# A change to a kernel

A Trainium2 kernel in raw Bass. Each change is traced through the code before it is run; then its result is given, and at the end why.

## The inputs

From the reference program:

~~~python
kernel_name = 'mk_gnn_preln_d2_gnn_r32_e559c8'
~~~

The reference program's inputs, by name, type and shape:

~~~text
x: float32 [512, 1024]
src: int32 [8192]
dst: int32 [8192]
edge_weight: float32 [8192]
L0_gnn_W_hh: float32 [2048, 1024]
L0_gnn_b_hh: float32 [1024]
L0_gnn_W_oo: float32 [2048, 1024]
L0_gnn_b_oo: float32 [1024]
L0_gnn_W_ho: float32 [2048, 1024]
L0_gnn_b_ho: float32 [1024]
L0_gnn_W_a: float32 [1024, 1]
L0_gnn_b_a: float32 [1]
L0_gnn_W_hn: float32 [2048, 1024]
L0_gnn_b_hn: float32 [1024]
L0_gnn_W_on: float32 [2048, 1024]
L0_gnn_b_on: float32 [1024]
L1_gnn_W: float32 [1024, 1024]
L1_gnn_b: float32 [1024]
~~~

## The kernel

This version passes the check below. Parts that the changes do not touch are left out, as marked.

~~~python
from contextlib import ExitStack
import concourse.bass as bass
from concourse import mybir
from concourse.alu_op_type import AluOpType as ALU
ACT = mybir.ActivationFunctionType
AX = mybir.AxisListType
F32, F32R, BF16, F16 = mybir.dt.float32, mybir.dt.float32r, mybir.dt.bfloat16, mybir.dt.float16
F8, U8, I32 = mybir.dt.float8e4, mybir.dt.uint8, mybir.dt.int32
P = 128
EPS = 1e-5
TINY = 1e-30
BIG = float(2 ** 20)
MARK = 64.0
# ... lines 14 to 19 stand in the diff
    runs.append((T - first, TILE_OO, first - TILE_OO))
    runs.append((T - TILE_OO, TILE_HH, TILE_OO - TILE_HH))
    runs.append((T - TILE_HH, 0, TILE_HH))
    return runs
class Step:
    def __init__(self, eng, sem):
        self.eng, self.sem, self.n = eng, sem, 0
    def __call__(self, ins):
        self.n += 1
        ins.then_inc(self.sem, 1)
        self.eng.wait_ge(self.sem, self.n)
def build(nc, x, src, dst, edge_w, W_hh, b_hh, W_oo, b_oo, W_ho, b_ho, W_a, b_a, W_hn, b_hn, W_on, b_on,
          W_1, b_1, out):
    N, D = x.shape
    E = src.shape[0]
    B, K, T = N // P, D // P, E // P
    H = D // 2
    CT = 8
    NC = T // CT
    CE = CT * P
    RUNS = tile_order(T)
    TE = T - TILE_HH
    kind_of = lambda i: 0 if i < T - TILE_OO else 1
    kinds = [(W_ho, b_ho), (W_oo, b_oo)]
    UNITS = 2 * len(kinds)
    C_TOP = K * UNITS
    C_HH = C_TOP + 2 * K
    C_BOT = C_HH + 2 * K
# ... lines 48 to 53 stand in the diff
        elif C_HH <= c < C_BOT:
            w, row = W_hh, (c - C_HH) * P
        elif c < C_L1:
            bottom = c >= C_BOT
            q, k = (c - (C_BOT if bottom else C_TOP)) // K, c % K
            w, row = (W_hn if bool(q) != bottom else W_on), bottom * D + k * P
        else:
            w, row = W_1, (c - C_L1) * P
        return w[row:row + P, :]
    with ExitStack() as ctx:
        place = [(nc.sbuf_base + 31) // 32 * 32]
        size = {F32: 4, F32R: 4, I32: 4, BF16: 2, F16: 2, U8: 1}
        def sb(name, shape, dt, over=None):
            n = size[dt]
            for d in shape[1:]:
                n *= d
            at = place[0] if over is None else over
            t = nc.alloc_sbuf_tensor_at(name, shape, dt, offset=at)
            if over is None:
                place[0] += (n + 31) // 32 * 32
                assert place[0] <= nc.sbuf_usable_end, (name, place[0])
            return t, at
        def sem(name):
            return ctx.enter_context(nc.semaphore(name))
        banks = ctx.enter_context(nc.psum_tensor("banks", [P, 8 * H], F32))
        bank = [banks[:, i * H:(i + 1) * H] for i in range(8)]
        xf, at = sb("xf", [P, B, D], F32)
        STAGE = 8
        stage, _ = sb("stage", [P, STAGE, H], F32, over=at)
        fT_hi, _ = sb("fT_hi", [P, K, N], F32R)
        fT_lo, _ = sb("fT_lo", [P, K, N], F32R)
        SLOTS = 4
        w_raw, at = sb("w_raw", [P, SLOTS, D], F32)
        out_stage, _ = sb("out_stage", [P, 8, H], F32, over=at)
        w_hi, at = sb("w_hi", [P, 4, D], F32R)
        w_lo, _ = sb("w_lo", [P, 4, D], F32R)
        RING = 4
        pair_size = 2 * (3 + 1) * N * 2
        pick_dst = [sb(f"pick_dst{r}", [P, 2, 3, N], BF16, over=at + r * pair_size)[0] for r in range(RING)]
        pick_src = [sb(f"pick_src{r}", [P, 2, N], BF16, over=at + r * pair_size + 2 * 3 * N * 2)[0]
                    for r in range(RING)]
        member, at = sb("member", [P, B, E], U8)
        hn_hi, _ = sb("hn_hi", [P, B, D], F32R, over=at)
# ... lines 97 to 108 stand in the diff
        masked, _ = sb("masked", [P, CE], U8)
        lift, at = sb("lift", [P, CE], F32)
        tally, _ = sb("tally", [P, E // 2], U8, over=at)
        ids_row, _ = sb("ids_row", [T, 2, P], I32, over=at)
        ids_rowf, _ = sb("ids_rowf", [T, 3, P], F32, over=at + 2 * P * 4)
        e_part, at_e = sb("e_part", [P, 3, T], F32)
        pair_row, _ = sb("pair_row", [1, 3, T // 2], F32, over=at_e)
        nibble, _ = sb("nibble", [1, T // 8, 4], F32, over=at_e + 3 * T // 2 * 4)
        ident, _ = sb("ident", [P, P], F32)
        node_no, _ = sb("node_no", [P, N], F16)
# ... lines 119 to 124 stand in the diff
        tile_lo, _ = sb("tile_lo", [T, 2], F32)
        pair_word, _ = sb("pair_word", [1, T // 8], I32)
        w_col, at = sb("w_col", [P, T, 4], BF16)
        part16, _ = sb("part16", [P, T], BF16)
        rest, _ = sb("rest", [P, T], F32, over=at)
        at_w = at
# ... lines 131 to 136 stand in the diff
        ba_rep, _ = sb("ba_rep", [P, 1], F32)
        ones_f, _ = sb("ones_f", [P, 1], F32)
        nhalf, _ = sb("nhalf", [P, B], F32)
        stats, _ = sb("stats", [P, B, 2, 6], F32)
        mv, _ = sb("mv", [P, B, 2], F32)
        veps, _ = sb("veps", [P, B], F32)
        rstd, _ = sb("rstd", [P, B], F32)
        count, _ = sb("count", [P, B, 2], F32)
        cmax, _ = sb("cmax", [P, B, NC], F32)
        deg_in, _ = sb("deg_in", [P, B], F32)
        deg_out, _ = sb("deg_out", [P, B], F32)
        wsum, _ = sb("wsum", [P, B], F32)
        w_out, _ = sb("w_out", [P, B], F32)
        f_dst, _ = sb("f_dst", [P, B], F32)
        f_src, _ = sb("f_src", [P, B], F32)
        rden, _ = sb("rden", [P, B], F32)
        mx, _ = sb("mx", [P, B], F32)
        mrest, _ = sb("mrest", [P, B], F32)
        mpart, _ = sb("mpart", [P, B, 3], BF16)
        table = [[nc.dram_tensor(f"table{k}{s}", [N, D], F32, kind="Internal").ap() for s in range(2)]
                 for k in range(3)]
        h_row = nc.dram_tensor("h_row", [N, D], F32, kind="Internal").ap()
        lift_row = nc.dram_tensor("lift_row", [NC, CT, P], F32, kind="Internal").ap()
        h_out = sem("h_out"); hh_in = [[sem(f"hh_in{side}{r}") for r in range(TILE_HH)] for side in range(2)]; hhT_ready = sem("hhT_ready"); hh_hi_done = sem("hh_hi_done"); hh_lo_done = sem("hh_lo_done"); hh_logits = sem("hh_logits"); h_back = sem("h_back")
        words_ready = sem("words_ready"); x_in = [sem(f"x_in{b}") for b in range(B)]
        ids_in = sem("ids_in"); wa_in = sem("wa_in")
        dst_in = [sem(f"dst_in{s}") for s in range(REPS)]
        bias_in = [sem(f"bias_in{s}") for s in range(2)]
        w_in = [sem(f"w_in{s}") for s in range(SLOTS)]
        stored = [sem(f"stored{s}") for s in range(STAGE)]
        row_in = [sem(f"row_in{s}") for s in range(ROWS)]
        hi_done = sem("hi_done"); lo_done = sem("lo_done"); chunk_used = sem("chunk_used")
        bank_done = sem("bank_done"); evac = sem("evac")
# ... lines 170 to 173 left out
        fT_hi_done = sem("fT_hi_done"); fT_lo_done = sem("fT_lo_done")
        member_done = sem("member_done"); count_done = sem("count_done"); edge_done = sem("edge_done")
# ... lines 176 to 181 left out
        hn_hi_done = sem("hn_hi_done"); hn_lo_done = sem("hn_lo_done")
        z_done = sem("z_done"); x_again = sem("x_again")
        x2_step = sem("x2_step"); t_ready = sem("t_ready"); out_ready = sem("out_ready")
# ... lines 185 to 193 stand in the diff
                else:
                    eng.wait_ge(bank_done, before + max(j, 1))
            elif unit == TOP:
                if j in (1, 7):
                    eng.wait_ge(chunk_used, first + (2 * K if j == 1 else K))
                else:
                    eng.wait_ge(bank_done, before + (j - 1 if j > 1 else 6))
            elif j == (3 if unit == HH else 7):
# ... lines 202 to 223 stand in the diff
        def send_lift(eng, c):
            eng.wait_ge(lift_ready, c + 1)
            for a in range(0, P, 32):
                eng.dma_start(lift_row[c, :, a:a + 32], liftT[a:a + CT, c % 2, :]).then_inc(lift_out, 16)
        def fetch_lift(eng, c):
            eng.wait_ge(lift_out, 16 * 4 * (c + 1))
            eng.wait_ge(count_done, 2 * B)
            if c >= 1:
                eng.wait_ge(max_done, B * c)
            eng.dma_start(lift[:, :], lift_row[c].rearrange("t p -> (t p)").partition_broadcast(P)).then_inc(lift_in, 16)
        block = ctx.enter_context(nc.Block())
        AB = ((0, 0), (0, 1), (1, 0))
        fT, wS, hn, adjT = (fT_hi, fT_lo), (w_hi, w_lo), (hn_hi, hn_lo), (adjT_hi, adjT_lo)
        @block.sync
        def _(sp):
            for b in range(B):
                sp.dma_start(xf[:, b, :], x[b * P:(b + 1) * P, :]).then_inc(x_in[b], 16)
            for a, arr in enumerate((src, dst, edge_w)):
                tgt = ids_row[:, a, :] if a < 2 else ids_rowf[:, a, :]
                for i0, t0, n in RUNS:
                    sp.dma_start(tgt[i0:i0 + n], arr[t0 * P:(t0 + n) * P].rearrange("(t p) -> t p", p=P)).then_inc(ids_in, 16)
# ... lines 245 to 251 stand in the diff
            for c in range(SLOTS):
                load(c)
            sp.dma_start(wa_rep[:, :], W_a.rearrange("d o -> (d o)").partition_broadcast(P)).then_inc(wa_in, 16)
            sp.dma_start(ba_rep[:, :], b_a.partition_broadcast(P)).then_inc(wa_in, 16)
            load_bias(0, b_ho)
# ... lines 257 to 273 stand in the diff
                load(c)
            sp.wait_ge(evac, 8 * UNITS + 8)
            load_bias(4, b_hh)
            for c in range(C_HH + LEAD, C_BOT + SLOTS):
                load(c)
            for c in range(SP_LIFT, NC):
                send_lift(sp, c)
                fetch_lift(sp, c)
            sp.wait_ge(me_done, 1)
            load_bias(5, b_1)
            sp.dma_start(hf[:, :, :], h_row.rearrange("(b p) d -> p b d", p=P)).then_inc(h_back, 16)
            sp.wait_ge(hn_lo_done, B)
            for c in range(C_BOT + SLOTS, C_BOT + K):
                load(c)
            for b in range(B):
                sp.dma_start(hf[:, b, :], x[b * P:(b + 1) * P, :]).then_inc(x_again, 16)
            for c in range(C_BOT + K, C_END):
                load(c)
            for j in range(8):
                m, n = j // 2, j % 2
                sp.wait_ge(out_ready, j + 1)
                sp.dma_start(out[m * P:(m + 1) * P, n * H:(n + 1) * H], out_stage[:, j, :]).then_inc(out_stored, 16)
            sp.wait_ge(out_stored, 16 * 8)
        @block.gpsimd
        def _(pool):
# ... lines 299 to 301 left out
            pool.iota(node_id[:, :], [[P, B]], base=0, channel_multiplier=1,
# ... lines 303 to 307 left out
            pool.affine_select(out=ident[:, :], in_=ident[:, :], compare_op=ALU.not_equal, fill=1.0, base=0,
                               pattern=[[-1, P]], channel_multiplier=1).then_inc(consts, 1)
            pool.wait_ge(consts, 6)
            def power(n, dst_t, src_t, ready, done):
                pool.wait_ge(ready, n)
# ... lines 313 to 341 stand in the diff
                pool.wait_ge(adj_done, T // 2 + pair - (RING - 1))
                t = 2 * pair
                pool.tensor_scalar(pick_src[pair % RING][:, 0, :], node_no[:, :], ids_f[:, 0, t:t + 1], None,
# ... lines 345 to 348 left out
        def _(act):
            def dst_rep_load(c):
                i0 = c * CT
                for p0, t0, n in RUNS:
                    a, z = max(i0, p0), min(i0 + CT, p0 + n)
                    if a < z:
                        t = t0 + a - p0
                        act.dma_start(dst_rep[:, c % REPS, (a - i0) * P:(z - i0) * P],
                                      dst[t * P:(t + z - a) * P].partition_broadcast(P)).then_inc(dst_in[c % REPS], 16)
            def hi(c):
                act.wait_ge(w_in[c % SLOTS], 16 * (c // SLOTS + 1))
                if c >= 4:
                    act.wait_ge(chunk_used, c - 3)
                act.activation(w_hi[:, c % 4, :], w_raw[:, c % SLOTS, :], ACT.Copy).then_inc(hi_done, 1)
# ... lines 363 to 367 left out
            for f in range(K):
                act.wait_ge(hT_ready, f + 1)
                act.activation(fT_hi[:, f, :], bank[f][:, :], ACT.Copy).then_inc(fT_hi_done, 1)
            hi(2)
# ... lines 372 to 385 stand in the diff
                if half or b:
                    act.wait_ge(count_done, half * B + b)
                act.activation(tally[:, :], member[:, b, half * (E // 2):(half + 1) * (E // 2)], ACT.Copy,
                               accum_out=count[:, b, half:half + 1]).then_inc(count_done, 1)
            def high_of_edges(side):
                for g in range(K // 2):
                    act.wait_ge(hhT_ready, side * (K // 2) + g + 1)
                    act.activation(fT_hi[:, 2 * g:2 * g + 2, side * 2 * P:(side + 1) * 2 * P],
                                   bank[4 + g].rearrange("p (f e) -> p f e", f=2), ACT.Copy).then_inc(hh_hi_done, 1)
            sends = {after: c for c, after in enumerate(SEND_AFTER)}
            fetches = {after: c for c, after in enumerate(FETCH_AFTER)}
            for c in range(4, C_BOT):
                if c == C_HH + 4:
                    act.wait_ge(chunk_used, C_HH)
                    high_of_edges(0)
# ... lines 401 to 412 stand in the diff
                    count_nodes(1, c - 20)
                if c in sends:
                    send_lift(act, sends[c])
# ... lines 416 to 418 left out
            def pick(pair, tiles, first_pair):
                slot = pair % RING
# ... lines 421 to 428 left out
                part = pick_src[slot][:, tiles[0]:2, :]
                act.activation(part, part.bitcast(F16), ACT.Relu, bias=ones_f[:, 0:1], scale=-1.0).then_inc(odd_ready, 1)
            for pair in range(T // 2):
                if pair == 0:
                    act.wait_ge(hh_logits, TILE_HH)
# ... lines 434 to 439 left out
            for s in range(B):
                act.wait_ge(adjT_done, s + 1)
                act.activation(adjwT[:, s, :], bank[4 + s][:, :], ACT.Copy).then_inc(adjwT_ready, 1)
            for pair in range(EARLY, T // 2):
                pick(pair, (1,), T // 2)
                if pair % CT == CT - 1:
                    act.wait_ge(h_back, 16)
                    b = pair // CT
                    act.activation(hn_hi[:, b, :], hf[:, b, :], ACT.Copy).then_inc(hn_hi_done, 1)
            for s in range(B):
                act.wait_ge(adjT_done, B + s + 1)
                act.activation(adjT_hi[:, s, :], bank[4 + s][:, :], ACT.Copy).then_inc(adjT_hi_done, 1)
            for c in range(C_BOT, C_BOT + 4):
                hi(c)
            for f in range(K):
                act.wait_ge(z_done, f + 1)
                act.activation(fT_hi[:, f, :], bank[f][:, :], ACT.Copy).then_inc(fT_hi_done, 1)
            act.wait_ge(adjwT_ready, B)
            for s in range(B):
                act.activation(adjT_hi[:, s, :], adjwT[:, s, :], ACT.Copy).then_inc(adjT_hi_done, 1)
# ... lines 460 to 466 left out
            for f in range(K):
                act.wait_ge(z_done, K + f + 1)
                act.activation(fT_hi[:, f, :], bank[f][:, :], ACT.Copy).then_inc(fT_hi_done, 1)
# ... lines 470 to 472 left out
        def _(dve):
            step = Step(dve, own)
            def build_member(c, b):
                if b == 0:
                    dve.wait_ge(dst_in[c % REPS], 16 * dst_loads(c))
                ins = dve.tensor_scalar(member[:, b, c * CE:(c + 1) * CE], dst_rep[:, c % REPS, :],
                                        node_id[:, b:b + 1], MARK, ALU.is_equal, ALU.mult)
                if b == B - 1:
                    ins.then_inc(member_done, 1)
# ... lines 482 to 496 left out
            def lo(c):
                dve.wait_ge(hi_done, c + 1)
                if c >= 4:
                    dve.wait_ge(chunk_used, c - 3)
                dve.tensor_tensor(w_lo[:, c % 4, :], w_raw[:, c % SLOTS, :], w_hi[:, c % 4, :].bitcast(F32), ALU.subtract
                                  ).then_inc(lo_done, 1)
            norm_stats(range(B), x_in)
            dve.tensor_scalar(veps[:, :], mv[:, :, 1], EPS, None, ALU.add).then_inc(var_ready, 1)
            lo(0)
            dve.wait_ge(rstd_ready, 1)
            for b in range(B):
                dve.tensor_scalar(xf[:, b, :], xf[:, b, :], mv[:, b, 0:1], rstd[:, b:b + 1], ALU.subtract,
                                  ALU.mult).then_inc(h_pre, 1)
            dve.wait_ge(ids_in, 16 * 3 * len(RUNS))
            step(dve.tensor_copy(ids_rowf[:, 0:2, :], ids_row[:, 0:2, :]))
            dve.wait_ge(consts, 6)
            block_no = ids_row[:, 0, :].bitcast(F32)
            step(dve.tensor_scalar(block_no, ids_rowf[:, 1, :], float(P), None, ALU.is_ge))
            for b in range(2, B):
                step(dve.scalar_tensor_tensor(block_no, ids_rowf[:, 1, :], float(b * P), block_no, ALU.is_ge, ALU.add))
            dve.tensor_reduce(tile_lo[:, 0:1], block_no, AX.X, ALU.min)
# ... lines 518 to 523 stand in the diff
                    "o (p r) -> o p r", r=2), AX.X, op))
            for k in range(4):
                ins = dve.memset(nibble[:, :, k:k + 1], float(16 ** k))
            step(ins)
            step(dve.scalar_tensor_tensor(pair_row[:, 2, :], pair_row[:, 1, :], 4.0, pair_row[:, 0, :], ALU.mult, ALU.add))
            step(dve.tensor_tensor(nibble[:, :, :], nibble[:, :, :], pair_row[:, 2, :].rearrange("o (w k) -> o w k", k=4),
                                   ALU.mult))
            step(dve.tensor_reduce(pair_row[:, 0, 0:T // 8], nibble[:, :, :], AX.X, ALU.add))
            dve.tensor_copy(pair_word[:, :], pair_row[:, 0, 0:T // 8]).then_inc(words_ready, 1)
            def split3(parts, whole, n):
                src_ap = whole
                for k in range(3):
                    step(dve.tensor_copy(part16[:, :], src_ap))
                    step(dve.tensor_copy(parts[:, k, :], part16[:, :]))
                    if k < 2:
                        step(dve.tensor_tensor(rest[:, :], src_ap, parts[:, k, :], ALU.subtract))
                        src_ap = rest[:, :]
            for f in range(K):
# ... lines 542 to 559 stand in the diff
                dve.transpose(liftT[:, c % 2, :], lifted[:, c % 2, :]).then_inc(lift_ready, 1)
            def chunk_max(c):
                dve.wait_ge(lift_in, 16 * (c + 1))
                for b in range(B):
                    if c or b:
# ... lines 565 to 570 stand in the diff
                for j in range(8):
                    e = 8 * u + j
                    bank_ready(dve, u, j)
                    dve.wait_ge(stored[e % STAGE], 16 * (e // STAGE))
                    n = j % 2
                    dve.tensor_tensor(stage[:, e % STAGE, :], bank[j][:, :], bias[:, kind % 2, n * H:(n + 1) * H],
                                      ALU.add).then_inc(evac, 1)
            for c in range(1, 4):
                lo(c)
            split3(w_part, ids_f[:, 2, :], T)
            dve.memset(w_col[:, :, 0:1], 1.0)
            step(dve.tensor_copy(w_col[:, :, 1:4], w_part.rearrange("p k t -> p t k")))
            step(dve.memset(lifted[:, :, :], 0.0))
            dve.wait_ge(words_ready, 1)
            dve.wait_ge(wa_in, 32)
            def keep_top(banks):
                for j in banks:
                    m, n = j // 2, j % 2
                    bank_ready(dve, TOP, j)
                    dve.tensor_tensor(xf[:, m, n * H:(n + 1) * H], bank[j][:, :],
                                      bias[:, 0 if m < BLOCK_H else 1, n * H:(n + 1) * H], ALU.add).then_inc(evac, 1)
            def low_of_edges(side):
                for g in range(K // 2):
                    dve.wait_ge(hh_hi_done, side * (K // 2) + g + 1)
                    part = (slice(None), slice(2 * g, 2 * g + 2), slice(side * 2 * P, (side + 1) * 2 * P))
                    dve.tensor_tensor(fT_lo[part], bank[4 + g].rearrange("p (f e) -> p f e", f=2),
                                      fT_hi[part].bitcast(F32), ALU.subtract).then_inc(hh_lo_done, 1)
            lifts = {after: c for c, after in enumerate(LIFT_AFTER)}
            maxes = {after: c for c, after in enumerate(MAX_AFTER)}
# ... lines 600 to 613 stand in the diff
                    step(dve.tensor_reduce(deg_in[:, :], count[:, :, :], AX.X, ALU.add))
                if c == C_TOP + 11:
                    dve.wait_ge(bias_in[1], 32)
                    dve.wait_ge(bias_in[0], 32)
                    for s in range(STAGE):
                        dve.wait_ge(stored[s], 16 * UNITS)
                    keep_top(range(2, 8))
                if c == C_HH + 3:
                    keep_top(range(2))
                    low_of_edges(0)
                if c == C_HH + 7:
                    low_of_edges(1)
                if c in lifts:
# ... lines 627 to 629 left out
            dve.wait_ge(bias_in[0], 48)
            for r in range(TILE_HH):
# ... lines 632 to 636 left out
                dve.scalar_tensor_tensor(h_edge[:, 0, r, :], h_edge[:, 0, r, :], 0.0, wa_rep[:, :], ALU.max, ALU.mult,
                                         accum_out=logit[:, TE + r:TE + r + 1]).then_inc(hh_logits, 1)
            def spread(word, pair, parts, first_pair):
                k, slot = pair % 4, pair % RING
# ... lines 641 to 643 left out
                with dve.Fori(lo_b, hi_b + 1) as b:
                    for r in range(2):
                        t = pair * 2 + r
                        dve.scalar_tensor_tensor(pick_dst[slot][:, r, :, bass.ds(b * P, P)],
                                                 node_no[:, None, bass.ds(b * P, P)].broadcast_to([P, 3, P]),
                                                 ids_f[:, 1, t:t + 1], parts[:, :, t:t + 1].broadcast_to([P, 3, P]),
                                                 ALU.is_equal, ALU.mult)
                dve.memset(pair_end[:, first_pair + pair:first_pair + pair + 1], 0.0).then_inc(pair_ready, 1)
# ... lines 652 to 658 stand in the diff
                    spread(words[pair // 4], pair, w_part, 0)
                if t == TE - 2:
                    chunk_max(6)
            chunk_max(7)
            dve.wait_ge(max_done, B * NC)
            step(dve.tensor_reduce(mx[:, :], cmax[:, :, :], AX.X, ALU.max))
# ... lines 665 to 685 left out
            dve.tensor_tensor(w_out[:, :], mrest[:, :], deg_out[:, :], ALU.mult).then_inc(wdeg_ready, 1)
            dve.wait_ge(fac_ready, 1)
            for b in range(B):
                dve.tensor_scalar(adj[:, b, :], bank[b][:, :], f_dst[:, b:b + 1], None, ALU.mult).then_inc(adj_ready, 1)
# ... lines 690 to 692 left out
            dve.tensor_tensor(me[:, :], rest[:, :], lb[:, :], ALU.subtract).then_inc(arg_ready, 1)
# ... lines 694 to 708 left out
            for b in range(B):
                dve.tensor_scalar(adj[:, b, :], bank[b][:, :], rden[:, b:b + 1], None, ALU.mult).then_inc(adj_ready, 1)
            def low_of(dst_t, s, psum, hi_t, hi_sem, hi_n, done):
                dve.wait_ge(hi_sem, hi_n)
                dve.tensor_tensor(dst_t[:, s, :], psum, hi_t[:, s, :].bitcast(F32), ALU.subtract).then_inc(done, 1)
# ... lines 714 to 725 left out
            def second_x(m):
                for n in range(2):
# ... lines 728 to 730 left out
                    dve.scalar_tensor_tensor(xf[:, m, a:z], xf[:, m, a:z], 0.0, hf[:, m, a:z], ALU.max,
                                             ALU.add).then_inc(x2_step, 1)
                dve.wait_ge(x2_step, 2 * m + 2)
                norm_stats((m,))
            def root(m):
                dve.tensor_scalar(veps[:, :], mv[:, :, 1], EPS, None, ALU.add).then_inc(var_ready, 1)
            def second_h(m):
                dve.wait_ge(rstd_ready, 2 + m)
                step(dve.tensor_tensor(rstd[:, m:m + 1], rstd[:, m:m + 1], f_src[:, m:m + 1], ALU.mult))
                dve.tensor_scalar(hf[:, m, :], xf[:, m, :], mv[:, m, 0:1], rstd[:, m:m + 1], ALU.subtract,
                                  ALU.mult).then_inc(h_pre, 1)
# ... lines 742 to 762 left out
            dve.wait_ge(bias_in[1], 48)
            for j in range(8):
# ... lines 765 to 768 left out
                dve.scalar_tensor_tensor(out_stage[:, j, :], out_stage[:, j, :], 0.0, xf[:, m, a:z], ALU.max,
                                         ALU.add).then_inc(out_ready, 1)
        @block.tensor
        def _(pe):
# ... lines 773 to 784 left out
                        ins.then_inc(hT_ready, 1)
            pe.wait_ge(words_ready, 1)
            pe.wait_ge(ids_ready, 1)
# ... lines 788 to 798 stand in the diff
                    for p, (a, b) in enumerate(AB):
                        ins = pe.matmul(bank[j][:, :], fT[a][:, k, m * P:(m + 1) * P],
                                        wS[b][:, slot, n * H:(n + 1) * H],
                                        start=(k == 0 and p == 0), stop=(k == K - 1 and p == 2))
                    if k == K - 1 and j != banks[-1]:
# ... lines 804 to 812 stand in the diff
                chunk(C_TOP + k, k, k % 4, range(2, 8), 8 * UNITS - 8)
            for k in range(K):
                chunk(C_TOP + K + k, k, k % 4, range(2), 8 * UNITS - 8)
            def transpose_edges(side):
                for r in range(TILE_HH):
                    pe.wait_ge(hh_in[side][r], 16)
                for g in range(K // 2):
                    if side == 0:
                        pe.wait_ge(evac, 8 * UNITS + g + 3)
# ... lines 822 to 830 left out
            pe.wait_ge(evac, 8 * UNITS + 8)
            for k in range(2 * K):
                if k == K - 2:
                    transpose_edges(1)
                side = k // K
                pe.wait_ge(hh_lo_done, side * (K // 2) + (k % K) // 2 + 1)
                pe.wait_ge(lo_done, C_HH + k + 1)
                for j in range(2 * TILE_HH):
# ... lines 839 to 843 left out
                    if k == 2 * K - 1 and j < 2 * TILE_HH - 1:
                        ins.then_inc(bank_done, 1)
                ins.then_inc(chunk_used, 1)
# ... lines 847 to 858 left out
            def adj_sum(first_pair, deg):
                for pair in range(T // 2):
                    k, slot = pair % 4, pair % RING
# ... lines 862 to 887 left out
            pe.wait_ge(hh_logits, TILE_HH)
# ... lines 889 to 920 left out
            def products(c0, blocks):
                banks = range(2 * blocks[0], 2 * blocks[-1] + 2)
                for k in range(K // 2):
                    chunk(c0 + k, k, k % 4, banks, None)
                for m in blocks:
                    for k in range(K // 2, K):
                        if m == blocks[0]:
                            pe.wait_ge(lo_done, c0 + k + 1)
                        for n in range(2):
# ... lines 930 to 933 left out
                            if k == K - 1 and 2 * m + n != banks[-1]:
                                ins.then_inc(bank_done, 1)
                        if m == blocks[-1]:
                            ins.then_inc(chunk_used, 1)
            features(range(B), 0, 0, True)
            pe.wait_ge(fT_lo_done, 2 * K)
# ... lines 940 to 944 left out
            pe.wait_ge(fT_lo_done, 3 * K)
# ... lines 946 to 964 left out
~~~

## The check

Each version is built for the chip and then run in the instruction-level simulator with its race detector on. The run must end, and the outputs must be finite and agree with the reference within bounds. A version can fail by a data race, a semaphore race, a deadlock, NaN or inf, wrong values, a read of memory that it has not written, or a refusal by the build. The simulator fills memory that was never written with NaN and refuses most reads of bytes that still belong to an earlier tile.

## Change 1, to the kernel above

~~~diff
--- before.py
+++ after.py
@@ -14,6 +14,7 @@
 MARK_F8 = 2.0
 TILE_HH, TILE_OO = 2, 12
 BLOCK_H = 1
+EARLY_TILES = 16
 def tile_order(T):
     first = 16
     runs = [(0, first, T - first)]
@@ -48,6 +49,10 @@
     C_L1 = C_BOT + 2 * K
     C_END = C_L1 + K
     def chunk_rows(c):
+        if c < 2 * K:
+            q, half, side = c % 4, c // K, (c // 4) % 2
+            row = side * D + 2 * q * P
+            return W_ho[row:row + 2 * P, half * H:(half + 1) * H].rearrange("(k p) d -> p k d", k=2)
         if c < C_TOP:
             u, k = c // K, c % K
             w, row = kinds[u // 2][0], (u % 2) * D + k * P
@@ -97,12 +102,12 @@
         hn_lo, _ = sb("hn_lo", [P, B, D], F32R, over=at + B * D * 4)
         hf, _ = sb("hf", [P, B, D], F32, over=at + 2 * B * D * 4)
         adjwT, _ = sb("adjwT", [P, B, N], F32, over=at + 3 * B * D * 4)
-        ROWS, REPS = 5, 6
+        ROWS, REPS = 5, 4
         rows, at = sb("rows", [P, ROWS, 2, D], F32)
-        dst_rep, _ = sb("dst_rep", [P, REPS, CE], I32, over=at)
         adjT_hi, _ = sb("adjT_hi", [P, B, N], F32R, over=at + ROWS * 2 * D * 4 - 2 * B * N * 4)
         adjT_lo, _ = sb("adjT_lo", [P, B, N], F32R, over=at + ROWS * 2 * D * 4 - B * N * 4)
         h_edge, at = sb("h_edge", [P, 2, TILE_HH, D], F32)
+        dst_rep, _ = sb("dst_rep", [P, REPS, CE], I32, over=at)
         adj, _ = sb("adj", [P, B, N], F32, over=at)
         wa_rep, _ = sb("wa_rep", [P, D], F32)
         bias, at = sb("bias", [P, 2, D], F32)
@@ -119,6 +124,7 @@
         zeros, _ = sb("zeros", [P, P], BF16)
         ids_f, _ = sb("ids_f", [P, 3, T], F32)
         ids_i, _ = sb("ids_i", [P, 2, T], I32)
+        ids_half, _ = sb("ids_half", [P, 2, 2, EARLY_TILES], I32)
         node_id, _ = sb("node_id", [P, B], F32)
         w_part, _ = sb("w_part", [P, 3, T], F32, over=at_e)
         pair_end, _ = sb("pair_end", [P, T], BF16)
@@ -131,6 +137,7 @@
         logit, at = sb("logit", [P, T], F32)
         ex, _ = sb("ex", [P, T], F32, over=at)
         lb, _ = sb("lb", [P, T], F32)
+        logit2, _ = sb("logit2", [P, EARLY_TILES], F32)
         lifted, _ = sb("lifted", [P, 2, 32], F32)
         liftT, _ = sb("liftT", [P, 2, 32], F32)
         me, _ = sb("me", [P, T], F32, over=at_w + T * 4)
@@ -185,9 +192,16 @@
         out_stored = sem("out_stored")
         TOP, HH, BOT, L1 = UNITS, UNITS + 1, UNITS + 2, UNITS + 3
         first_chunk = {TOP: C_TOP, HH: C_HH, BOT: C_BOT, L1: C_L1}
-        done_before = {TOP: 7 * UNITS, HH: 7 * UNITS + 6, BOT: 7 * UNITS + 9, L1: 7 * UNITS + 15}
+        in_halves = 4 * 3
+        in_units = in_halves + 7 * (UNITS - 2)
+        done_before = {TOP: in_units, HH: in_units + 6, BOT: in_units + 9, L1: in_units + 15}
+        def half_ready(eng, part, m):
+            if m == B - 1:
+                eng.wait_ge(chunk_used, 4 * (part + 1))
+            else:
+                eng.wait_ge(bank_done, 3 * part + m + 1)
         def bank_ready(eng, unit, j):
-            first, before = first_chunk.get(unit, K * unit), done_before.get(unit, 7 * unit)
+            first, before = first_chunk.get(unit, K * unit), done_before.get(unit, in_halves + 7 * (unit - 2))
             if unit == BOT:
                 if j in (1, 7):
                     eng.wait_ge(chunk_used, first + (K if j == 1 else 2 * K))
@@ -202,22 +216,28 @@
                 eng.wait_ge(chunk_used, first + (2 * K if unit == HH else K))
             else:
                 eng.wait_ge(bank_done, before + j + 1)
-        MIX = 48
-        EDGES_BY = [0] * C_BOT
-        for c in range(20, C_BOT):
-            if c < 28:
-                n = 2 * (c - 19)
-            elif c < 36:
-                n = 16 + min(2 * (c - 27), 13 + (c - 34))
+        MIX, WHOLE = 48, 2
+        JOBS = [(i, 0) for i in range(EARLY_TILES)]
+        for i in range(EARLY_TILES):
+            JOBS += [(i, 1), (EARLY_TILES + i, WHOLE)]
+        JOBS += [(i, WHOLE) for i in range(2 * EARLY_TILES, TE)]
+        JOBS_MIX = MIX + EARLY_TILES
+        last_job = {i: n for n, (i, part) in enumerate(JOBS)}
+        JOBS_BY = [0] * C_BOT
+        for c in range(13, C_BOT):
+            if c < 22:
+                n = min(2 * (c - 12), EARLY_TILES)
+            elif c < 38:
+                n = EARLY_TILES + 2 * (c - 21)
             elif c < C_HH:
-                n = 30 + min(c - 35, 10)
+                n = 48 + (c - 37)
             else:
-                n = min(40 + (c - C_HH + 1) // 2, MIX)
-            EDGES_BY[c] = n
-        LIFT_AFTER = (24, 28, 33, 38, 46, C_HH + 15)
-        SEND_AFTER = (26, 30, 34, 40, 47, C_HH + 15)
-        FETCH_AFTER = (27, 31, 36, 42, C_HH, C_HH + 15)
-        MAX_AFTER = (29, 34, 38, 45, C_HH + 8)
+                n = min(58 + (c - C_HH + 1) // 2, JOBS_MIX)
+            JOBS_BY[c] = n
+        LIFT_AFTER = (30, 38, 40, 42, 50, C_HH + 15)
+        SEND_AFTER = (32, 40, 42, 44, 51, C_HH + 15)
+        FETCH_AFTER = (33, 41, 44, 47, C_HH + 5, C_HH + 15)
+        MAX_AFTER = (35, 43, 46, C_HH + 1, C_HH + 10)
         def pairs_after(i):
             return range(2 * i, 2 * i + 2) if i < TE - MIX - 1 else range(2 * i, T // 2)
         SP_LIFT = 6
@@ -245,7 +265,10 @@
             def load(c):
                 if c >= SLOTS:
                     sp.wait_ge(lo_done, c - SLOTS + 1)
-                sp.dma_start(w_raw[:, c % SLOTS, :], chunk_rows(c)).then_inc(w_in[c % SLOTS], 16)
+                to = w_raw[:, c % SLOTS, :]
+                if c < 2 * K:
+                    to = to.rearrange("p (k d) -> p k d", k=2)
+                sp.dma_start(to, chunk_rows(c)).then_inc(w_in[c % SLOTS], 16)
             def load_bias(n, vec):
                 sp.dma_start(bias[:, n % 2, :], vec.partition_broadcast(P)).then_inc(bias_in[n % 2], 16)
             LEAD = 7
@@ -257,17 +280,27 @@
             load_bias(1, b_oo)
             sp.wait_ge(h_ready, B)
             sp.dma_start(h_row.rearrange("(b p) d -> p b d", p=P), xf[:, :, :]).then_inc(h_out, 16)
-            for c in range(SLOTS, K + LEAD):
+            for c in range(SLOTS, 4 + LEAD):
                 load(c)
-            for u in range(UNITS):
+            for part in range(4):
+                for m in range(B):
+                    e = B * part + m
+                    sp.wait_ge(evac, e + 1)
+                    half = part // 2
+                    sp.dma_start(table[0][part % 2][m * P:(m + 1) * P, half * H:(half + 1) * H],
+                                 stage[:, e % STAGE, :]).then_inc(stored[e % STAGE], 16)
+                for c in range(4 * (part + 1) + LEAD, 4 * (part + 2) + LEAD if part < 3 else 3 * K + LEAD):
+                    load(c)
+            load_bias(2, b_hn)
+            for u in range(2, UNITS):
                 for j in range(8):
                     e = 8 * u + j
                     sp.wait_ge(evac, e + 1)
                     m, n = j // 2, j % 2
                     sp.dma_start(table[u // 2][u % 2][m * P:(m + 1) * P, n * H:(n + 1) * H],
                                  stage[:, e % STAGE, :]).then_inc(stored[e % STAGE], 16)
-                if u % 2 == 1:
-                    load_bias(2 + u // 2, (b_hn, b_on)[u // 2])
+                if u == UNITS - 1:
+                    load_bias(3, b_on)
                 for c in range(K * (u + 1) + LEAD, K * (u + 2) + LEAD):
                     load(c)
             for c in range(C_TOP + LEAD + K, C_HH + LEAD):
@@ -313,29 +346,39 @@
                 pool.tensor_tensor(dst_t[:, :], src_t[:, :], nhalf[:, :], ALU.pow).then_inc(done, 1)
             power(1, rstd, veps, var_ready, rstd_ready)
             pool.wait_ge(ids_ready, 1)
-            def fetch(i):
-                kind, slot = kind_of(i), i % ROWS
-                if i >= ROWS:
-                    pool.wait_ge(edge_done, i - ROWS + 1)
+            def fetch(n):
+                i, part = JOBS[n]
+                kind, slot = kind_of(i), n % ROWS
+                cols = slice(0, D) if part == WHOLE else slice(part * H, (part + 1) * H)
+                if n >= ROWS:
+                    pool.wait_ge(edge_done, n - ROWS + 1)
                 for side in range(2):
-                    pool.indirect_dma_start(out=rows[:, slot, side, :], out_offset=None, in_=table[kind][side],
-                                            in_offset=bass.IndirectOffsetOnAxis(ap=ids_i[:, side, i:i + 1], axis=0)
+                    rows_of, ids = table[kind][side], ids_i[:, side, i:i + 1]
+                    if part != WHOLE:
+                        rows_of, ids = rows_of.rearrange("n (h d) -> (n h) d", h=2), ids_half[:, part, side, i:i + 1]
+                    pool.indirect_dma_start(out=rows[:, slot, side, cols], out_offset=None, in_=rows_of,
+                                            in_offset=bass.IndirectOffsetOnAxis(ap=ids, axis=0)
                                             ).then_inc(row_in[slot], 16)
-            def tables_stored(kind):
+            def tables_stored(times):
                 for s in range(STAGE):
-                    pool.wait_ge(stored[s], 16 * 2 * (kind + 1))
-            pool.wait_ge(h_out, 16)
-            for side in range(2):
-                for r in range(TILE_HH):
-                    i = TE + r
-                    pool.indirect_dma_start(out=h_edge[:, side, r, :], out_offset=None, in_=h_row,
-                                            in_offset=bass.IndirectOffsetOnAxis(ap=ids_i[:, side, i:i + 1], axis=0)
-                                            ).then_inc(hh_in[side][r], 16)
-            tables_stored(0)
-            for i in range(TE):
-                if i and kind_of(i) != kind_of(i - 1):
-                    tables_stored(kind_of(i))
-                fetch(i)
+                    pool.wait_ge(stored[s], 16 * times)
+            def fetch_h_edges():
+                pool.wait_ge(h_out, 16)
+                pool.wait_ge(member_done, NC)
+                for side in range(2):
+                    for r in range(TILE_HH):
+                        i = TE + r
+                        pool.indirect_dma_start(out=h_edge[:, side, r, :], out_offset=None, in_=h_row,
+                                                in_offset=bass.IndirectOffsetOnAxis(ap=ids_i[:, side, i:i + 1], axis=0)
+                                                ).then_inc(hh_in[side][r], 16)
+            for n, (i, part) in enumerate(JOBS):
+                times = 2 * (kind_of(i) + 1) if part else 1
+                if n == 0 or times != stored_times:
+                    tables_stored(times)
+                    stored_times = times
+                if n == 3 * EARLY_TILES:
+                    fetch_h_edges()
+                fetch(n)
             power(1, f_dst, wsum, wsum_ready, fac_ready)
             power(1, f_src, w_out, wdeg_ready, fac_ready)
             for pair in range(T // 2):
@@ -372,14 +415,22 @@
             for c in range(REPS):
                 dst_rep_load(c)
             hi(3)
+            def evacuate_half(part):
+                if part == 0:
+                    act.wait_ge(h_out, 16)
+                else:
+                    act.wait_ge(evac, B * part)
+                for m in range(B):
+                    e = B * part + m
+                    half_ready(act, part, m)
+                    if e >= STAGE:
+                        act.wait_ge(stored[e % STAGE], 16 * (e // STAGE))
+                    act.activation(stage[:, e % STAGE, :], bank[m][:, :], ACT.Copy).then_inc(evac, 1)
             def evacuate(u):
-                if u == 0:
-                    act.wait_ge(h_out, 16)
                 for j in range(8):
                     e = 8 * u + j
                     bank_ready(act, u, j)
-                    if e >= STAGE:
-                        act.wait_ge(stored[e % STAGE], 16 * (e // STAGE))
+                    act.wait_ge(stored[e % STAGE], 16 * (e // STAGE))
                     act.activation(stage[:, e % STAGE, :], bank[j][:, :], ACT.Copy).then_inc(evac, 1)
             def count_nodes(half, b):
                 act.wait_ge(member_done, (half + 1) * NC // 2)
@@ -401,12 +452,13 @@
                 if c == C_HH + 8:
                     high_of_edges(1)
                 hi(c)
-                if c == 11:
-                    for r in range(REPS, NC):
-                        act.wait_ge(member_done, r - REPS + 1)
-                        dst_rep_load(r)
-                if c in (11, 27):
-                    evacuate((c - 11) // K)
+                if 5 <= c < 5 + NC - REPS:
+                    act.wait_ge(member_done, c - 4)
+                    dst_rep_load(c - 1)
+                if c in (7, 15):
+                    evacuate_half(c // 4 - 1)
+                if c == 27:
+                    evacuate(2)
                 if c in (15, 16, 17, 18):
                     count_nodes(0, c - 15)
                 if c in (20, 21, 22, 23):
@@ -518,6 +570,8 @@
             dve.tensor_reduce(tile_lo[:, 1:2], block_no, AX.X, ALU.max).then_inc(idsf_ready, 1)
             dve.wait_ge(idsT_ready, 1)
             step(dve.tensor_copy(ids_f[:, :, :], bank[K - 1][:, 0:3 * T].rearrange("p (a t) -> p a t", a=3)))
+            for half in range(2):
+                dve.tensor_scalar(ids_half[:, half, :, :], ids_f[:, 0:2, 0:EARLY_TILES], 2.0, float(half), ALU.mult, ALU.add)
             dve.tensor_copy(ids_i[:, :, :], ids_f[:, 0:2, :]).then_inc(ids_ready, 1)
             for k, op in enumerate((ALU.min, ALU.max)):
                 step(dve.tensor_reduce(pair_row[:, k, :], bank[K - 1][0:1, (3 + k) * T:(4 + k) * T].rearrange(
@@ -542,18 +596,24 @@
                 dve.wait_ge(fT_hi_done, f + 1)
                 dve.tensor_tensor(fT_lo[:, f, :], bank[f][:, :], fT_hi[:, f, :].bitcast(F32), ALU.subtract
                                   ).then_inc(fT_lo_done, 1)
-            def edge(i):
-                r = i % ROWS
-                dve.wait_ge(row_in[r], (i // ROWS + 1) * 32)
-                step(dve.tensor_tensor(rows[:, r, 0, :], rows[:, r, 0, :], rows[:, r, 1, :], ALU.add))
-                dve.scalar_tensor_tensor(rows[:, r, 0, :], rows[:, r, 0, :], 0.0, wa_rep[:, :], ALU.max, ALU.mult,
-                                         accum_out=logit[:, i:i + 1]).then_inc(edge_done, 1)
+            def edge(n):
+                i, part = JOBS[n]
+                r = n % ROWS
+                cols = slice(0, D) if part == WHOLE else slice(part * H, (part + 1) * H)
+                to = logit2[:, i:i + 1] if part == 1 else logit[:, i:i + 1]
+                dve.wait_ge(row_in[r], (n // ROWS + 1) * 32)
+                step(dve.tensor_tensor(rows[:, r, 0, cols], rows[:, r, 0, cols], rows[:, r, 1, cols], ALU.add))
+                dve.scalar_tensor_tensor(rows[:, r, 0, cols], rows[:, r, 0, cols], 0.0, wa_rep[:, cols], ALU.max, ALU.mult,
+                                         accum_out=to).then_inc(edge_done, 1)
             def lift_chunk(c):
                 a, z = c * CT, (c + 1) * CT
-                dve.wait_ge(edge_done, min(z, TE))
+                dve.wait_ge(edge_done, max(last_job[i] for i in range(a, min(z, TE))) + 1)
                 if c == NC - 1:
                     dve.wait_ge(hh_logits, TILE_HH)
-                step(dve.tensor_scalar(lb[:, a:z], logit[:, a:z], ba_rep[:, 0:1], None, ALU.add))
+                if a < EARLY_TILES:
+                    step(dve.scalar_tensor_tensor(lb[:, a:z], logit[:, a:z], ba_rep[:, 0:1], logit2[:, a:z], ALU.add, ALU.add))
+                else:
+                    step(dve.tensor_scalar(lb[:, a:z], logit[:, a:z], ba_rep[:, 0:1], None, ALU.add))
                 step(dve.tensor_scalar(lifted[:, c % 2, 0:CT], lb[:, a:z], BIG, None, ALU.add))
                 if c >= 2:
                     dve.wait_ge(lift_out, 16 * 4 * (c - 1))
@@ -565,6 +625,18 @@
                         dve.wait_ge(max_done, B * c + b)
                     dve.tensor_tensor_reduce(masked[:, :], lift[:, :], member[:, b, c * CE:(c + 1) * CE], 1.0 / MARK, 0.0,
                                              ALU.mult, ALU.max, cmax[:, b, c:c + 1]).then_inc(max_done, 1)
+            def evacuate_half(part):
+                dve.wait_ge(bias_in[0], 16)
+                dve.wait_ge(h_out, 16)
+                dve.wait_ge(evac, B * part)
+                n = part // 2
+                for m in range(B):
+                    e = B * part + m
+                    half_ready(dve, part, m)
+                    if e >= STAGE:
+                        dve.wait_ge(stored[e % STAGE], 16 * (e // STAGE))
+                    dve.tensor_tensor(stage[:, e % STAGE, :], bank[B + m][:, :], bias[:, 0, n * H:(n + 1) * H],
+                                      ALU.add).then_inc(evac, 1)
             def evacuate(u):
                 kind = u // 2
                 dve.wait_ge(bias_in[kind % 2], 16 * (kind // 2 + 1))
@@ -600,14 +672,14 @@
             done = 0
             for c in range(4, C_BOT):
                 lo(c)
-                if c < 20:
-                    for part in (2 * (c - 4), 2 * (c - 4) + 1):
-                        build_member(part // B, part % B)
-                for i in range(done, EDGES_BY[c]):
-                    edge(i)
-                done = max(done, EDGES_BY[c])
-                if c == 19:
-                    evacuate(1)
+                if c < 4 + NC:
+                    for b in range(B):
+                        build_member(c - 4, b)
+                if c in (11, 19):
+                    evacuate_half(c // 4 - 1)
+                for n in range(done, JOBS_BY[c]):
+                    edge(n)
+                done = max(done, JOBS_BY[c])
                 if c == 35:
                     evacuate(3)
                     dve.wait_ge(count_done, 2 * B)
@@ -652,7 +724,7 @@
             words = [dve.value_load(pair_word[0:1, q:q + 1], min_val=0, max_val=16 ** 4 - 1) for q in range(T // 8)]
             chunk_max(5)
             for t in range(MIX, TE):
-                edge(t)
+                edge(EARLY_TILES + t)
                 if t % CT == CT - 1 or t == TE - 1:
                     lift_chunk(t // CT)
                 for pair in pairs_after(t - MIX):
@@ -788,11 +860,9 @@
             for b in range(B):
                 ins = pe.transpose(bank[K - 1][:, b * P:(b + 1) * P], xf[:, b, (K - 1) * P:K * P], ident[:, :])
             ins.then_inc(hT_ready, 1)
-            def chunk(c, k, slot, banks, evac_wait, first=False):
+            def chunk(c, k, slot, banks, evac_wait):
                 pe.wait_ge(lo_done, c + 1)
                 for j in banks:
-                    if first and k == 0:
-                        pe.wait_ge(fT_lo_done, j + 1)
                     if k == 0 and evac_wait is not None:
                         pe.wait_ge(evac, evac_wait + (j + 1))
                     m, n = j // 2, j % 2
@@ -804,9 +874,27 @@
                         ins.then_inc(bank_done, 1)
                 ins.then_inc(chunk_used, 1)
             ALL = range(8)
-            for k in range(K):
-                chunk(k, k, k % 4, ALL, None, first=True)
-            with pe.Fori(1, UNITS) as u:
+            def half_chunk(part, q):
+                c, base = 4 * part + q, B * (part % 2)
+                pe.wait_ge(lo_done, c + 1)
+                for i in range(2):
+                    k = 2 * q + i
+                    if part == 0:
+                        pe.wait_ge(fT_lo_done, max(B, k + 1))
+                    for m in range(B):
+                        if part >= 2 and k == 0:
+                            pe.wait_ge(evac, B * (part - 2) + m + 1)
+                        for p, (a, b) in enumerate(AB):
+                            ins = pe.matmul(bank[base + m][:, :], fT[a][:, k, m * P:(m + 1) * P],
+                                            wS[b][:, c % 4, i * H:(i + 1) * H],
+                                            start=(k == 0 and p == 0), stop=(k == K - 1 and p == 2))
+                        if k == K - 1 and m < B - 1:
+                            ins.then_inc(bank_done, 1)
+                ins.then_inc(chunk_used, 1)
+            for part in range(4):
+                for q in range(4):
+                    half_chunk(part, q)
+            for u in range(2, UNITS):
                 for k in range(K):
                     chunk(u * K + k, k, k % 4, ALL, u * 8 - 8)
             for k in range(K):
~~~

### Trace

1. The diff in order.
- Constants and `chunk_rows`: `EARLY_TILES = 16`; chunks 0..15 become half-width column blocks of `W_ho`.
- SBUF: `REPS` 6 to 4; `dst_rep` moves from `rows` to `h_edge`; `ids_half` and `logit2` are new.
- `in_halves`, `in_units`, `half_ready`: new `bank_done` numbering. `JOBS`, `JOBS_BY` and the lift schedules are replaced.
- SP: 3-D weight loads, stores per part, bias 2 and 3 placement.
- Pool: `fetch(n)` over jobs, `tables_stored(times)`, a later `fetch_h_edges`.
- ACT: `evacuate_half(0/2)`, spread `dst_rep_load`. DVE: `ids_half`, `edge(n)`, `lift_chunk`, `evacuate_half(1/3)`, the member schedule.
- PE: `half_chunk`, and units 2 and 3 unrolled.

2. Sizes. Eight banks of `H` fp32 give H=512, D=1024, K=8. B=4 fits the four blocks. The old builder ran 16 chunks of two parts = 32 = NC*B, so NC=8, T=64, TE=62, UNITS=4. C_TOP=32, C_HH=48, C_BOT=64. `ids_half` and `logit2` add 256+64 bytes; growth is small.

3. Do weights and matmuls agree? c=4*part+q gives side=part%2, half=part//2, rows side*D+256q. The load places k=0,1 at columns 0:H and H:2H of the slot. PE uses `wS[b][:, c % 4, i*H:(i+1)*H]` with k=2q+i. Part 2, q=3: c=11, slot 3, half 1, side 0, k=6,7. The 3-D destination is [P,2,512], equal to the source. Agreed.

4. Bank reuse. Part 0 writes banks 0..3 after `fT_lo_done` >= 4; k=7 raises the wait to 8, so part 1 may take banks 4..7. Part 2 at k=0 waits evac 1..4 and part 3 waits 5..8. Unit 2 waits `u * 8 - 8 + j+1` = 9..16: banks 0..3 drained by part 2 (9..12), 4..7 by part 3 (13..16). Unit 3 waits 17..24, TOP still starts from 24. The two evacuating engines are serialised by `wait_ge(evac, B * part)`, and unit 2's last chunk cannot finish before evac 16, which orders `evacuate(2)` too. No bank is shared by two engines at once.

5. Counts. Each part gives 3 `bank_done`: part 3, m=0 waits 10, which is 9+1. Four parts give 12, units 2 and 3 bring 26 = `in_units`. Old 28 against new 26: two units gave 14, four parts give 12. `chunk_used` is one per chunk; part 3, m=3 waits 16; unit 2, j=7 waits 24. These agree.

6. Stage and stores. e=4*part+m. Slots 0..3 carry parts 0 and 2, slots 4..7 parts 1 and 3. e=8 waits `stored[0]` >= 16, e=16 waits 32. Each slot has two stores for table 0 and four in all, so `keep_top`'s 64 stands. `stage` overlays `xf`: both evacuators wait `h_out`, and PE has transposed `xf` before its first half chunk. Can `load_bias(2)` overwrite `b_ho` early? SP has passed evac 16, after the last read of `bias[:, 0]` in part 3. Closed.

7. Queues, early part. SP loads 4..10, stores part 0, loads 11..14, stores part 1, loads 15..18, stores part 2, loads 19..22, stores part 3, loads 23..30, then from 31 and 39 up to 46; the next range starts at 47. No chunk is missing or doubled.
ACT c=7 drains part 0 (needs chunks 0..3). DVE c=11 needs hi(11), hence load(11), which follows the part 0 stores. ACT c=15 needs load(15), which follows evac 8 from DVE c=11. DVE c=19 needs load(19), after part 2. DVE lo(20) needs `chunk_used` 17, hence evac 16, given at c=19. No cycle.

8. `dst_rep`. ACT c=5..8 loads 4..7 after `member_done` 1..4; DVE builds member c-4 at c=4..11. Load 4 overwrites slot 0 after member 0. Member 7 at DVE c=11 needs the load from ACT c=8, whose hi(8) needs `chunk_used` 5. `dst_rep` is 4*1024*4 = 16384 bytes and `h_edge` 2*2*1024*4 = 16384. `fetch_h_edges` waits `member_done, NC`, so the last reader has finished. The body of `dst_loads` is left out.

9. Jobs. There are 16 + 32 + 30 = 78 jobs. From n=48, i=n-16, so `edge(EARLY_TILES + t)` with t=48 is job 64, i=48; the last is job 77, i=61. `fetch(n)` waits `edge_done` n-4, freeing slot n%5, and each job adds 32 to its `row_in`. DMA increments of different jobs do not mix: the next fetch into a slot follows the DVE edge that waited for the full count, the completion rule the Trainium skill's DMA page asks for.
`tables_stored` takes 1 for jobs 0..15, 2 from 16, 4 from job 68 (i=52). DVE meets job 0 at c=13 after part 1 (c=11), job 16 at c=22 after part 3 (c=19). Jobs up to 63 have i<=47, kind 0.

10. Who writes `ids_half`? Two DVE `tensor_scalar` calls after the stepped `ids_f` copy, before the `ids_i` copy that increments `ids_ready`. Only the later copy signals. DVE is strict FIFO by the Trainium skill's PSUM page. A wait on that later instruction covers its predecessors, as `build_member` also relies on. Values 2*id+half up to 1023 are exact in fp32. The view `n (h d) -> (n h) d` has row pitch H, so row 2*id+half is the wanted half. [P,1] ids and a [P,512] destination match.

11. Half-table reads beside half-table writes: jobs 0..15 gather even rows of the view, columns 0:H, while SP may still store parts 2 and 3 into columns H:2H. Do bytes overlap? Parts 0 and 1 wrote 0:H and were waited for through `stored` >= 16 on all slots. The bytes are disjoint. The operand view names the whole table, so a detector that charges the whole view would object; one that follows gathered addresses would not. The Trainium skill does not say. This stays the main doubt.

12. Logits. Part 0 sums columns 0:H into `logit`, part 1 the rest into `logit2`; `lift_chunk` adds both and `ba`. Chunks 0 and 1 cover all 16 entries. Required counts are 31, 47, 32, 48, 56, 64; `JOBS_BY` at c=30, 38, 40, 42, 50, 63 is 34, 49, 51, 53, 59, 64. All are met before DVE waits on its own increment. Chunks 6 and 7 need 72 and 78, reached at t=55 and t=61.

13. Lift ring. Sends at ACT 32, 40, 42, 44, 51, 63 follow lifts at DVE 30, 38, 40, 42, 50, 63. Fetches at 33, 41, 44, 47, 53, 63 need maxima from DVE 35, 43, 46, 49, 58 for the previous chunk, always an earlier iteration. Maxima follow their fetches. Lift 3 at 42 needs send 1 at 40; lift 5 at 63 needs send 3 at 44. The first fetch waits all eight counts, finished at ACT 23, so `tally` is dead.

14. `fetch_h_edges` follows fetch(47), which needs `edge_done` 43, reached at DVE c=35. PE needs the rows near chunk 48, and ACT first blocks on `hhT_ready` at c=52. No cycle.

15. Weighing: bank counts, slots, aliases and queues all close. The riskiest new access is the gather from the half-stored table; `pool.wait_ge(stored[s], 16 * times)` orders the bytes it really reads, the remaining stores touching the other column half. The forecast is a pass, with that detector question as the residual.

Verdict before the run: it passes the check (chance of passing: 77 in 100).

### Result

The version failed with a semaphore race.

~~~text
SemaphoreRace: Activation (I-1374) waits for semaphore $162 lift_out >= 192, which can be met by Activation (I-1357) (incremented it to 144), Activation (I-1358) (incremented it to 160), Activation (I-1359) (incremented it to 176), Activation (I-1360) (incremented it to 192) and also by Activation (I-1368) (incremented it to 208), Activation (I-1369) (incremented it to 224), Activation (I-1370) (incremented it to 240), Activation (I-1371) (incremented it to 256): on hardware the wait may pass after either.
~~~

## Trying a fix

`fetch_lift(act, 2)` waits for `lift_out` >= 16 * 4 * 3 = 192. I-1357 to I-1360 are the four stores of `send_lift(act, 2)`, 144 to 192; I-1368 to I-1371 are those of `send_lift(act, 3)`, 208 to 256. The new `SEND_AFTER` puts send 3 at c == 44, where `FETCH_AFTER` puts fetch 2. The loop body prints the send first; the fetch likely stands in the left-out lines after it. So send 3 is issued before the wait, with send 2 possibly in flight, and its increments can fill the count. A repair can order send 3 after the 192 wait. Sending at 45 does so; moving fetch 2 to 43 would make it wait for `chunk_max(1)` of that same iteration. No other send precedes the previous fetch. The same order covers the wait for 192 in `lift_chunk(4)`.

~~~diff
--- before.py
+++ after.py
@@ -236,5 +236,5 @@
             JOBS_BY[c] = n
         LIFT_AFTER = (30, 38, 40, 42, 50, C_HH + 15)
-        SEND_AFTER = (32, 40, 42, 44, 51, C_HH + 15)
+        SEND_AFTER = (32, 40, 42, 45, 51, C_HH + 15)
         FETCH_AFTER = (33, 41, 44, 47, C_HH + 5, C_HH + 15)
         MAX_AFTER = (35, 43, 46, C_HH + 1, C_HH + 10)
~~~

Send 3 now follows fetch 2 at 44 and precedes fetch 3 at 47, so its increments come after the 192 wait. Lift 3, at DVE 42, is ready by then. `lift_chunk(5)` at 63 waits for 256, given by send 3, and send 4 at 51 follows fetch 3. No count or space changes and no cycle appears. The remaining risk is a second fault in later code, or the whole-table view in the half gathers. Chance of passing: 86 in 100.

The patched version passed the check.

The run confirms the cure in the simulator; the patched version was not run on a chip. The first guess, that fetch 2 stands behind the send in left-out lines, agrees with the order of the instruction ids. The patch adds no wait: it moves send 3 behind fetch 2, with the waits of that fetch, and behind `hi(45)`. The whole-table view named in the forecast passed the check too. The printed tuples show no other place to mend.

## Why change 1 failed

The Trainium skill's DMA page gives the deciding rule: while two DMAs share a semaphore, engine increments of the later one can fill the count before the earlier one has fully landed. On a chip, fetch 2 could thus read stale bytes of `lift_row[2]`. Before the change the tuples alternated: send 2 at 34, fetch 2 at 36, send 3 at 40.

The trace in hindsight. Step 13 is where the race was missed: the orders it lists hold, but they do not suffice. It listed the sends and the fetches separately and tested only that each wait would eventually be met. It never asked which increments could meet it. Merging the printed tuples gives send 2, send 3, fetch 2. The final entries, both `C_HH + 15`, show that a send must precede a fetch within one iteration, since fetch 5 needs send 5.

Step 9 applied the mixing test to `row_in`, but step 13 did not apply it to `lift_out`. Step 15's "all close" leaned on step 13.

Step 11 left open the gather through the full-table view beside right-half stores. The patched version keeps that gather and passed, so the check accepts it.

To carry over. When a change retimes increments and waits that share one cumulative semaphore, merge their issue order. For each wait, check that every increment it does not count is ordered after that wait, or after the increments it counts. Here that means that send 3 must be issued after a wait for the full count of send 2. Showing that every wait is eventually reached is not enough.
